# First node-rows phase: degree factor folded into the layer-norm scale, step order and load gating rearranged, step-length and slowdown constants of the stagger planner retuned

A Trainium2 kernel in raw Bass, reviewed for correctness before it was run.

## The reference

~~~python
import numpy as np
import jax
import jax.numpy as jnp
def _softmax(x, axis=-1):
    return jax.nn.softmax(x, axis=axis)
def _gelu(x):
    return jax.nn.gelu(x, approximate=True)
def _silu(x):
    return jax.nn.silu(x)
def _sigmoid(x):
    return jax.nn.sigmoid(x)
def _layernorm(x, axis=-1, eps=1e-05):
    m = jnp.mean(x, axis=axis, keepdims=True)
    v = jnp.var(x, axis=axis, keepdims=True)
    return (x - m) / jnp.sqrt(v + eps)
def _scatter_add(tgt, idx, src, axis=0):
    return tgt.at[idx].add(src)
def _segment_sum(src, seg, n):
    return jax.ops.segment_sum(src, seg, n)
kernel_name = 'mk_gnn_preln_d4_gnn_r64_d8da99'
def setup_inputs(seed: int=0):
    np.random.seed(seed)
    _w = jnp.asarray
    def _rec_inputs():
        import jax
        import jax.numpy as jnp
        _gk = jax.random.key(seed)
        x = -0.000202 + 1 * jax.random.normal(jax.random.fold_in(_gk, 1), (100000, 128), jnp.float32)
        src = jax.random.randint(jax.random.fold_in(_gk, 2), (25000,), 0, 100000, jnp.int32)
        dst = jnp.minimum((100000 * jax.random.uniform(jax.random.fold_in(_gk, 3), (25000,)) ** 2.0).astype(jnp.int32), 99999)
        _o = jnp.argsort(dst, stable=True)
        src = src[_o]
        dst = dst[_o]
        edge_attr_2 = -0.000414295 + 0.999828 * jax.random.normal(jax.random.fold_in(_gk, 11), (25000, 2), jnp.float32)
        edge_weight = jax.random.uniform(jax.random.fold_in(_gk, 13), (25000,), jnp.float32, 0.0, 0.999999)
        return (x, src, dst, edge_attr_2, edge_weight)
    x, src, dst, edge_attr_2, edge_weight = _rec_inputs()
    def _L0_gnn_setup():
        import jax, jax.numpy as jnp
        import numpy as np
        N_NODES = 50000
        N_EDGES = 25000
        D_FEAT = 128
        key = jax.random.key(seed)
        k1, k2, k3 = jax.random.split(key, 3)
        x = jax.random.normal(k1, (N_NODES, D_FEAT), dtype=jnp.float32)
        edge_index = jax.random.randint(k2, (2, N_EDGES), 0, N_NODES, dtype=jnp.int64)
        edge_attr = jax.random.uniform(k3, (N_EDGES,), dtype=jnp.float32)
        return {'x': x, 'edge_index': edge_index, 'edge_attr': edge_attr}
    _L0_gnn_all = _L0_gnn_setup()
    _L0_gnn_in = {k: v for k, v in _L0_gnn_all.items() if k in ()}
    del _L0_gnn_all
    def _L1_gnn_setup():
        import jax, jax.numpy as jnp
        import numpy as np
        N_NODES = 100000
        N_EDGES = 25000
        D_IN = 128
        D_HID = 128
        def _sage_conv(x, src, dst, W_l, W_r, b, num_nodes):
            msgs = x[src]
            agg = jax.ops.segment_sum(msgs, dst, num_segments=num_nodes)
            deg = jax.ops.segment_sum(jnp.ones((src.shape[0],), x.dtype), dst, num_segments=num_nodes)
            agg = agg / jnp.maximum(deg, 1.0)[:, None]
            return agg @ W_l.T + b + x @ W_r.T
        key = jax.random.key(seed)
        ks = jax.random.split(key, 8)
        s = 1.0 / np.sqrt(D_IN)
        return {'x': jax.random.normal(ks[0], (N_NODES, D_IN), dtype=jnp.float32), 'edge_index': jax.random.randint(ks[1], (2, N_EDGES), 0, N_NODES, dtype=jnp.int64), 'W1_l': jax.random.uniform(ks[2], (D_HID, D_IN), jnp.float32, -s, s), 'W1_r': jax.random.uniform(ks[3], (D_HID, D_IN), jnp.float32, -s, s), 'b1': jnp.zeros((D_HID,), jnp.float32), 'W2_l': jax.random.uniform(ks[4], (D_HID, D_HID), jnp.float32, -s, s), 'W2_r': jax.random.uniform(ks[5], (D_HID, D_HID), jnp.float32, -s, s), 'b2': jnp.zeros((D_HID,), jnp.float32)}
    _L1_gnn_all = _L1_gnn_setup()
    _L1_gnn_in = {k: v for k, v in _L1_gnn_all.items() if k in ('W1_l', 'W1_r', 'b1', 'W2_l', 'W2_r', 'b2')}
    del _L1_gnn_all
    def _L2_gnn_setup():
        import jax, jax.numpy as jnp
        import numpy as np
        N_NODES = 50000
        N_EDGES = 12500
        IN_DIM = 128
        OUT_DIM = 128
        EDGE_DIM = 2
        LN_EPS = 1e-05
        key = jax.random.key(seed)
        ks = jax.random.split(key, 8)
        s = lambda fan_in: 1.0 / np.sqrt(fan_in)
        x = jax.random.normal(ks[0], (N_NODES, IN_DIM), dtype=jnp.float32)
        edge_attr = jax.random.normal(ks[1], (N_EDGES, EDGE_DIM), dtype=jnp.float32)
        mW1 = jax.random.normal(ks[2], (2 * IN_DIM + EDGE_DIM, OUT_DIM), dtype=jnp.float32) * s(2 * IN_DIM + EDGE_DIM)
        mb1 = jnp.zeros((OUT_DIM,), jnp.float32)
        mW2 = jax.random.normal(ks[3], (OUT_DIM, OUT_DIM), dtype=jnp.float32) * s(OUT_DIM)
        mb2 = jnp.zeros((OUT_DIM,), jnp.float32)
        uW1 = jax.random.normal(ks[4], (IN_DIM + OUT_DIM, OUT_DIM), dtype=jnp.float32) * s(IN_DIM + OUT_DIM)
        ub1 = jnp.zeros((OUT_DIM,), jnp.float32)
        uW2 = jax.random.normal(ks[5], (OUT_DIM, OUT_DIM), dtype=jnp.float32) * s(OUT_DIM)
        ub2 = jnp.zeros((OUT_DIM,), jnp.float32)
        gamma = jnp.ones((OUT_DIM,), jnp.float32)
        beta = jnp.zeros((OUT_DIM,), jnp.float32)
        edge_index = jax.random.randint(ks[6], (2, N_EDGES), 0, N_NODES, dtype=jnp.int64 if jax.config.jax_enable_x64 else jnp.int32)
        return {'x': x, 'edge_attr': edge_attr, 'mW1': mW1, 'mb1': mb1, 'mW2': mW2, 'mb2': mb2, 'uW1': uW1, 'ub1': ub1, 'uW2': uW2, 'ub2': ub2, 'gamma': gamma, 'beta': beta, 'edge_index': edge_index}
    _L2_gnn_all = _L2_gnn_setup()
    _L2_gnn_in = {k: v for k, v in _L2_gnn_all.items() if k in ('mW1', 'mb1', 'mW2', 'mb2', 'uW1', 'ub1', 'uW2', 'ub2', 'gamma', 'beta')}
    del _L2_gnn_all
    def _L3_gnn_setup():
        import jax, jax.numpy as jnp
        import numpy as np
        N_NODES = 50000
        N_EDGES = 12500
        D = 128
        key = jax.random.key(seed)
        ks = jax.random.split(key, 6)
        x = jax.random.normal(ks[0], (N_NODES, D), dtype=jnp.float32)
        edge_index = jax.random.randint(ks[1], (2, N_EDGES), 0, N_NODES, dtype=jnp.int64)
        s = 1.0 / np.sqrt(D)
        W_self = jax.random.uniform(ks[2], (D, D), jnp.float32, -s, s)
        b_self = jax.random.uniform(ks[3], (D,), jnp.float32, -s, s)
        W_neighbor = jax.random.uniform(ks[4], (D, D), jnp.float32, -s, s)
        b_neighbor = jax.random.uniform(ks[5], (D,), jnp.float32, -s, s)
        return {'x': x, 'edge_index': edge_index, 'W_self': W_self, 'b_self': b_self, 'W_neighbor': W_neighbor, 'b_neighbor': b_neighbor}
    _L3_gnn_all = _L3_gnn_setup()
    _L3_gnn_in = {k: v for k, v in _L3_gnn_all.items() if k in ('W_self', 'b_self', 'W_neighbor', 'b_neighbor')}
    del _L3_gnn_all
    return {'x': x, 'src': src, 'dst': dst, 'edge_attr_2': edge_attr_2, 'edge_weight': edge_weight, 'L1_gnn_W1_l': _L1_gnn_in['W1_l'], 'L1_gnn_W1_r': _L1_gnn_in['W1_r'], 'L1_gnn_b1': _L1_gnn_in['b1'], 'L1_gnn_W2_l': _L1_gnn_in['W2_l'], 'L1_gnn_W2_r': _L1_gnn_in['W2_r'], 'L1_gnn_b2': _L1_gnn_in['b2'], 'L2_gnn_mW1': _L2_gnn_in['mW1'], 'L2_gnn_mb1': _L2_gnn_in['mb1'], 'L2_gnn_mW2': _L2_gnn_in['mW2'], 'L2_gnn_mb2': _L2_gnn_in['mb2'], 'L2_gnn_uW1': _L2_gnn_in['uW1'], 'L2_gnn_ub1': _L2_gnn_in['ub1'], 'L2_gnn_uW2': _L2_gnn_in['uW2'], 'L2_gnn_ub2': _L2_gnn_in['ub2'], 'L2_gnn_gamma': _L2_gnn_in['gamma'], 'L2_gnn_beta': _L2_gnn_in['beta'], 'L3_gnn_W_self': _L3_gnn_in['W_self'], 'L3_gnn_b_self': _L3_gnn_in['b_self'], 'L3_gnn_W_neighbor': _L3_gnn_in['W_neighbor'], 'L3_gnn_b_neighbor': _L3_gnn_in['b_neighbor']}
def reference(x, src, dst, edge_attr_2, edge_weight, L1_gnn_W1_l, L1_gnn_W1_r, L1_gnn_b1, L1_gnn_W2_l, L1_gnn_W2_r, L1_gnn_b2, L2_gnn_mW1, L2_gnn_mb1, L2_gnn_mW2, L2_gnn_mb2, L2_gnn_uW1, L2_gnn_ub1, L2_gnn_uW2, L2_gnn_ub2, L2_gnn_gamma, L2_gnn_beta, L3_gnn_W_self, L3_gnn_b_self, L3_gnn_W_neighbor, L3_gnn_b_neighbor):
    import jax
    import jax.numpy as jnp
    def _L0_gnn_ref(x, edge_index, edge_attr):
        import jax, jax.numpy as jnp
        import numpy as np
        N_NODES = 50000
        N_EDGES = 25000
        D_FEAT = 128
        row, col = (edge_index[0], edge_index[1])
        num_nodes = x.shape[0]
        deg = jax.ops.segment_sum(jnp.ones_like(edge_attr), row, num_segments=num_nodes)
        deg_inv_sqrt = jnp.where(deg > 0, deg ** (-0.5), 0.0)
        w = deg_inv_sqrt[row] * edge_attr * deg_inv_sqrt[col]
        w = jnp.where(row == col, 0.0, w)
        agg = jax.ops.segment_sum(w[:, None] * x[col], row, num_segments=num_nodes)
        out = agg + (deg_inv_sqrt * deg_inv_sqrt)[:, None] * x
        return out
    def _L1_gnn_ref(x, edge_index, W1_l, W1_r, b1, W2_l, W2_r, b2):
        import jax, jax.numpy as jnp
        import numpy as np
        N_NODES = 100000
        N_EDGES = 25000
        D_IN = 128
        D_HID = 128
        def _sage_conv(x, src, dst, W_l, W_r, b, num_nodes):
            msgs = x[src]
            agg = jax.ops.segment_sum(msgs, dst, num_segments=num_nodes)
            deg = jax.ops.segment_sum(jnp.ones((src.shape[0],), x.dtype), dst, num_segments=num_nodes)
            agg = agg / jnp.maximum(deg, 1.0)[:, None]
            return agg @ W_l.T + b + x @ W_r.T
        src, dst = (edge_index[0], edge_index[1])
        n = x.shape[0]
        h = jax.nn.relu(_sage_conv(x, src, dst, W1_l, W1_r, b1, n))
        h = jax.nn.relu(_sage_conv(h, src, dst, W2_l, W2_r, b2, n))
        return h
    def _L2_gnn_ref(x, edge_attr, mW1, mb1, mW2, mb2, uW1, ub1, uW2, ub2, gamma, beta, edge_index):
        import jax, jax.numpy as jnp
        import numpy as np
        N_NODES = 50000
        N_EDGES = 12500
        IN_DIM = 128
        OUT_DIM = 128
        EDGE_DIM = 2
        LN_EPS = 1e-05
        num_nodes = x.shape[0]
        src, dst = (edge_index[0], edge_index[1])
        msg_in = jnp.concatenate([x[src], x[dst], edge_attr], axis=-1)
        msgs = jnp.maximum(msg_in @ mW1 + mb1, 0.0) @ mW2 + mb2
        agg = jax.ops.segment_sum(msgs, dst, num_segments=num_nodes)
        cnt = jax.ops.segment_sum(jnp.ones((dst.shape[0],), x.dtype), dst, num_segments=num_nodes)
        agg = agg / jnp.clip(cnt, 1.0)[:, None]
        upd_in = jnp.concatenate([x, agg], axis=-1)
        upd = jnp.maximum(upd_in @ uW1 + ub1, 0.0) @ uW2 + ub2
        upd = upd + x
        mu = jnp.mean(upd, axis=-1, keepdims=True)
        var = jnp.mean(jnp.square(upd - mu), axis=-1, keepdims=True)
        return (upd - mu) * jax.lax.rsqrt(var + LN_EPS) * gamma + beta
    def _L3_gnn_ref(x, edge_index, W_self, b_self, W_neighbor, b_neighbor):
        import jax, jax.numpy as jnp
        import numpy as np
        N_NODES = 50000
        N_EDGES = 12500
        D = 128
        num_nodes = x.shape[0]
        src = edge_index[0]
        dst = edge_index[1]
        gathered = x[dst]
        seg_sum = jax.ops.segment_sum(gathered, src, num_segments=num_nodes)
        counts = jax.ops.segment_sum(jnp.ones_like(src, dtype=x.dtype), src, num_segments=num_nodes)
        mean = seg_sum / jnp.maximum(counts, 1.0)[:, None]
        x_self = x @ W_self.T + b_self
        neigh = mean @ W_neighbor.T + b_neighbor
        neigh = jnp.where((counts > 0)[:, None], neigh, 0.0)
        return jax.nn.relu(x_self + neigh)
    edge_index = jnp.stack([src, dst])
    h = jnp.maximum(_layernorm(x, axis=-1), 0.0)
    x = x + _L0_gnn_ref(h, edge_index, edge_weight)
    h = jnp.maximum(_layernorm(x, axis=-1), 0.0)
    x = x + _L1_gnn_ref(h, edge_index, L1_gnn_W1_l, L1_gnn_W1_r, L1_gnn_b1, L1_gnn_W2_l, L1_gnn_W2_r, L1_gnn_b2)
    h = jnp.maximum(_layernorm(x, axis=-1), 0.0)
    x = x + _L2_gnn_ref(h, edge_attr_2, L2_gnn_mW1, L2_gnn_mb1, L2_gnn_mW2, L2_gnn_mb2, L2_gnn_uW1, L2_gnn_ub1, L2_gnn_uW2, L2_gnn_ub2, L2_gnn_gamma, L2_gnn_beta, edge_index)
    h = jnp.maximum(_layernorm(x, axis=-1), 0.0)
    x = x + _L3_gnn_ref(h, edge_index, L3_gnn_W_self, L3_gnn_b_self, L3_gnn_W_neighbor, L3_gnn_b_neighbor)
    return x
_drawn_inputs = setup_inputs
def setup_inputs(seed=0):
    import zlib
    import numpy as np
    out = dict(_drawn_inputs(seed))
    spreads = {'L1_gnn_b1': (0.0, 0.295),
     'L1_gnn_b2': (0.0, 0.1),
     'L2_gnn_mb1': (0.0, 0.8),
     'L2_gnn_mb2': (0.0, 0.552),
     'L2_gnn_ub1': (0.0, 0.1),
     'L2_gnn_ub2': (0.0, 0.1),
     'L2_gnn_gamma': (1.0, 0.2),
     'L2_gnn_beta': (0.0, 0.1)}
    factors = {'edge_attr_2': 7.258, 'L3_gnn_b_self': 3.343, 'L3_gnn_b_neighbor': 6.151}
    for name, (base, spread) in spreads.items():
        noise = np.random.default_rng([zlib.crc32(name.encode()), seed]).standard_normal(out[name].shape)
        drawn = base * np.exp(spread * noise) if base else spread * noise
        out[name] = jnp.asarray(drawn.astype(out[name].dtype))
    for name, factor in factors.items():
        out[name] = (out[name] * factor).astype(out[name].dtype)
    return out
~~~

## The kernel before

This version passed the check below.

Parts that the change does not touch are left out, as marked.

~~~python
import concourse.bass as bass
from concourse import mybir
from concourse.bass import DynSlice
from contextlib import ExitStack
F32, I32 = mybir.dt.float32, mybir.dt.int32
BF16, F16 = mybir.dt.bfloat16, mybir.dt.float16
ALU = mybir.AluOpType
ACT = mybir.ActivationFunctionType
N, E, D = 100000, 25000, 128
P = 128
T = 4
CH = P * T
G = 5
NCH = -(-E // (G * CH)) * G
EP = NCH * CH
PAD = EP - E
HIQ = -(-(N + PAD) // (P * P))
NT = HIQ * P * P
DUMP = -(-(N + PAD) // P) * P
R = -(-(DUMP + CH) // (P * NCH)) * P * NCH
ZR = R // (P * NCH)
S = 2
GF = 8
GD = 8
EPS = 1e-5
C_DIS, C_INVS, C_INVD, C_IND = range(4)
G_SRC, G_DST, G_SRC3, G_DSTC = range(4)
A_SRC3, A_DST3, A_DST, A_SRC = range(4)
F_KEYS, F_KEYD, F_W, F_INVD, F_INVS = range(5)
def blocks(streams):
    return -(-N // (CH * streams))
def stream_base(c, streams=GD):
    return c * (N - blocks(streams) * CH) // (streams - 1)
VECTOR, SCALAR, TENSOR, GPSIMD = "vector", "scalar", "tensor", "gpsimd"
LENGTH = {"stats": (VECTOR, 810), "mean_var": (VECTOR, 300), "std": (SCALAR, 190), "rstd": (VECTOR, 94),
          "shift": (VECTOR, 73), "norm": (SCALAR, 1550), "h1_norm": (VECTOR, 1030), "square": (VECTOR, 70), "first": (VECTOR, 1050),
          "hidden": (TENSOR, 2600), "eaT": (VECTOR, 200), "match": (VECTOR, 1830), "combine": (TENSOR, 3400)}
LENGTH.update({n: (SCALAR, 500) for n in ("hT", "uhT", "h3T", "gT", "srcT", "dstT", "keep")})
LENGTH.update({n: (SCALAR, 570) for n in ("relu", "relu_u", "relu_d", "relu_m")})
LENGTH.update({n: (VECTOR, 600) for n in ("plus", "x2", "res", "gamma", "addx", "plus4", "out", "plus_s", "x2s",
                                          "plus_d", "x2d", "msg", "sumT", "beta")})
LENGTH.update({n: (TENSOR, 430) for n in ("turn", "turn_u", "turn3", "turn_g", "turn_s", "turn_d", "turn_e")})
LENGTH.update({n: (TENSOR, 1300) for n in ("mix", "mix_u", "mix_u2", "mix3", "mix_d", "message")})
LENGTH.update({n: (TENSOR, 870) for n in ("apply", "mix_s", "mix2_d")})
LENGTH.update({"mix2": (TENSOR, 1750), "turn_ea": (TENSOR, 110)})
LOAD = "load"
LENGTH["load"] = (LOAD, 5000)
HANDOFF = {LOAD: 0, VECTOR: 150, SCALAR: 300, TENSOR: 220, GPSIMD: 180}
def play(steps, streams, count, pick, slow=1.0):
    free, ready, starts = {}, [0] * streams, {}
    for i, n, c in pick(lambda n, c: max(ready[c], free.get(steps[n][0], 0)), ready, count):
        eng, length, beside = steps[n]
        length *= slow if eng == TENSOR else 1.0
        starts[i, n, c] = now = max(ready[c], free.get(eng, 0))
        if eng != LOAD:
            free[eng] = now + length
        ready[c] = now + length + HANDOFF[eng]
        if beside:
            free[GPSIMD] = max(free.get(GPSIMD, 0), now + length) + beside
    return starts
def stagger(order, streams, elsewhere=None, beside=None):
    steps = []
    for name in order:
        eng, length = (elsewhere or {}).get(name) or LENGTH.get(name) or LENGTH[name.split("_", 1)[1]]
        steps.append((eng, length, (beside or {}).get(name, 0)))
    size, best = len(order), None
    for apart in (0, 1000, 2000, 3000, 5000, 7000, 9000):
        def first_ready(start_of, ready, count):
            ready[:] = [c * apart for c in range(streams)]
            at = [0] * streams
            while min(at) < count * size:
                c = min((c for c in range(streams) if at[c] < count * size),
                        key=lambda c: (start_of(at[c] % size, c), ready[c], c))
                yield at[c] // size, at[c] % size, c
                at[c] += 1
        starts = play(steps, streams, 16, first_ready)
        for r in range(3, 12):
            begin = starts[r, 0, 0]
            period = (starts[15, 0, 0] - begin) / (15 - r)
            plan = []
            for c in range(streams):
                for n in range(size):
                    late, slot = divmod(starts[r, n, c] - begin, period)
                    plan.append((slot, int(late), c, n, order[n]))
            plan.sort()
            if (max(p[1] for p in plan) > 1 or min(p[1] for p in plan) < 0
                    or any(starts[r, size - 1, c] >= starts[r, 0, c] + period for c in range(streams))):
                continue
            ends = [starts[r, size - 1, c] for c in range(streams)]
            if order[-1] == "keep" and (ends != sorted(ends) or ends[-1] >= ends[0] + period):
                continue
            def planned(start_of, ready, count):
                for i in range(count + 1):
                    for _, late, c, n, _ in plan:
                        if 0 <= i - late < count:
                            yield i - late, n, c
            length = 0
            for slow in (1.0, 1.3):
                trial = play(steps, streams, 12, planned, slow)
                length += max(trial[11, size - 1, c] for c in range(streams)) - max(trial[5, size - 1, c] for c in range(streams))
            if best is None or length < best[0]:
                best = (length, plan)
    return best[1]
def rounds(eng, step, plan, n):
    def one_round(i, head=True, tail=True):
        for _, late, c, _, name in plan:
            if late == 0 and head:
                step(name, i, c)
            if late == 1 and tail:
                step(name, i - 1, c)
    one_round(0, tail=False)
    with eng.Fori(1, n - 1) as i:
        one_round(i)
    one_round(n - 1)
    one_round(n, head=False)
def tiles(f):
    for t in range(T):
        last = f(t)
    return last
def counter(order):
    return lambda i, step, n=len(order): i * n + (order + ["end"]).index(step) + 1
def start(eng, *sems):
    for s in sems:
        eng.sem_inc(s, 1)
LN = ["stats", "mean_var", "std", "rstd", "shift", "norm"]
def ln(prefix):
    return [prefix + s for s in LN]
def wait_alone(eng, ticks, sem, value):
    eng.wait_ge(sem, value)
    eng.sem_inc(ticks, 1)
class Norm:
    def __init__(self, sb, name, ticks):
        self.ticks = ticks
        self.st = sb(name + "_stats", [P, T, 6], F32)
        self.mv = sb(name + "_mean_var", [P, T, 2], F32)
        self.sd = sb(name + "_std", [P, T], F32)
        self.rs = sb(name + "_rstd", [P, T], F32)
        self.sh = sb(name + "_shift", [P, T], F32)
def norm_vector(nc, dve, done, at, i, pre, name, b, x):
    if name == pre + "stats":
        dve.wait_ge(done, at(i, name))
        tiles(lambda t: nc.vector.bn_stats(b.st[:, t, :], x[:, t, :])).then_inc(done, 1)
    if name == pre + "mean_var":
        wait_alone(dve, b.ticks, done, at(i, name))
        tiles(lambda t: nc.vector.bn_aggr(b.mv[:, t, :], b.st[:, t, :])).then_inc(done, 1)
    if name == pre + "rstd":
        dve.wait_ge(done, at(i, name))
        nc.vector.reciprocal(b.rs[:, :], b.sd[:, :]).then_inc(done, 1)
    if name == pre + "shift":
        dve.wait_ge(done, at(i, name))
        nc.vector.scalar_tensor_tensor(out=b.sh[:, :], in0=b.mv[:, :, 0], scalar=-1.0, in1=b.rs[:, :],
                                       op0=ALU.mult, op1=ALU.mult).then_inc(done, 1)
def norm_scalar(nc, act, done, at, i, pre, name, b, eps, out, x, func):
    if name == pre + "std":
        act.wait_ge(done, at(i, name))
        nc.scalar.activation(b.sd[:, :], b.mv[:, :, 1], ACT.Sqrt, bias=eps).then_inc(done, 1)
    if name == pre + "norm":
        act.wait_ge(done, at(i, name))
        tiles(lambda t: nc.scalar.activation(out[:, t, :], x[:, t, :], func,
                                             bias=b.sh[:, t:t + 1], scale=b.rs[:, t:t + 1])).then_inc(done, 1)
def transpose4(nc, ps, x, ident):
    return tiles(lambda t: nc.tensor.transpose(ps[:, t * P:(t + 1) * P], x[:, t, :], ident))
def rows_matmul(nc, ps, pairs, bias=None):
    for t in range(T):
# ... lines 165 to 171 left out
def columns_plus(nc, ps, w, xT, rows, ident):
    nc.tensor.matmul(ps[:, :], w, xT[:, :], start=True, stop=False)
    return tiles(lambda t: nc.tensor.matmul(ps[:, t * P:(t + 1) * P], rows[:, t, :], ident, is_transpose=True,
                                            start=False, stop=(t == T - 1)))
def combine_rows(nc, ps, same, msg):
# ... lines 177 to 181 left out
def combine_columns(nc, ps, same, msg):
    return tiles(lambda b: nc.tensor.matmul(ps[:, :], msg[:, b, :], same[:, b, :], start=(b == 0), stop=(b == T - 1)))
def apply_columns(nc, ps, sumT, w):
    return tiles(lambda a: nc.tensor.matmul(ps[:, a * P:(a + 1) * P], sumT[:, a:CH:T], w, start=True, stop=True))
class Tables:
    def __init__(self, nc):
        def dram(name, shape, dt):
            return nc.dram_tensor(name, shape, dt, kind="Internal").ap()
# ... lines 190 to 221 left out
def setup_phase(nc, k, tb, inp, hist):
    with ExitStack() as ctx:
        def sb(name, shape, dt):
            return ctx.enter_context(nc.sbuf_tensor(name, shape, dt))
        def sem(name):
            return ctx.enter_context(nc.semaphore(name))
# ... lines 228 to 252 left out
        tps = ctx.enter_context(nc.psum_tensor("tps", [P, 2, 512], F32))
# ... lines 254 to 435 left out
def small_table_phase(nc, tb, hist):
    with ExitStack() as ctx:
        def sb(name, shape, dt):
            return ctx.enter_context(nc.sbuf_tensor(name, shape, dt))
        W = HIQ * P
# ... lines 441 to 445 left out
        step = ctx.enter_context(nc.semaphore("table_step"))
        stored = ctx.enter_context(nc.semaphore("table_stored"))
        block = ctx.enter_context(nc.Block())
        @block.vector
        def _(dve):
# ... lines 451 to 458 left out
            dve.wait_ge(step, 3)
            nc.vector.tensor_tensor(val[:, :, C_DIS], rroot[:, :], val[:, :, C_IND], ALU.mult).then_inc(step, 1)
        @block.scalar
        def _(act):
# ... lines 463 to 473 left out
def add_rows(pool, table, rows, idx, signal, offset=0):
    for t in range(T):
        pool.indirect_dma_start(table, bass.IndirectOffsetOnAxis(ap=idx[:, t:t + 1], axis=0), rows[:, t, :], None,
                                element_offset=offset, compute_op=ALU.add).then_inc(signal, 16)
def phase_tools(ctx, nc, phase):
    sems = []
    def finish():
        nc.clear_and_free_semaphores(sems)
        nc.all_engine_barrier()
    ctx.callback(finish)
    def sb(name, shape, dt):
        return ctx.enter_context(nc.sbuf_tensor(f"{phase}_{name}", shape, dt))
    def sem(name):
        sems.append(nc.alloc_semaphore(f"{phase}_{name}"))
        return sems[-1]
    def banks(name, n):
        return [ctx.enter_context(nc.psum_tensor(f"{phase}_{name}{c}", [P, 512], F32)) for c in range(n)]
    return sb, sem, banks
def chunk_rows(table, i, c):
    return table[DynSlice(i * G + c, 1)].rearrange("c p f -> p c f")
def flat(x):
    return x.rearrange("p t f -> p (t f)")
def first_rows_phase(nc, k, tb, inp):
    with ExitStack() as ctx:
        sb, sem, _ = phase_tools(ctx, nc, "first")
        C = range(GF)
        NB = blocks(GF)
        x = [sb(f"x{c}", [P, T, D], F32) for c in C]
        h = [sb(f"h{c}", [P, T, D], F32) for c in C]
        y = [sb(f"y{c}", [P, T, D], F32) for c in C]
        deg = [sb(f"deg{c}", [P, T, 4], F32) for c in C]
        dis2 = [sb(f"dis2{c}", [P, T], F32) for c in C]
        b = [Norm(sb, f"n{c}", k.ticks) for c in C]
        loaded = [sem(f"loaded{c}") for c in C]
        stored = [sem(f"stored{c}") for c in C]
        done = [sem(f"done{c}") for c in C]
        L = range(G)
        all_idx = sb("all_idx", [P, NCH, 16], I32)
        all_ew = sb("all_ew", [P, NCH, T], F32)
        all_ends = sb("all_ends", [P, NCH, 2, T, 4], F32)
        rec = sb("rec", [P, NCH, 5, T], F32)
        neq = sb("neq", [P, NCH, T], F32)
        prod = sb("prod", [P, 2, NCH, T], F32)
        idx = [sb(f"idx{c}", [P, 2 * T], I32) for c in L]
        ends = [sb(f"ends{c}", [P, 2, T, 4], F32) for c in L]
        all_in, copied, rec_out, weighed = sem("all_in"), sem("copied"), sem("rec_out"), sem("weighed")
        idx_set = [sem(f"idx_set{c}") for c in L]
        ends_in = [sem(f"ends_in{c}") for c in L]
        block = ctx.enter_context(nc.Block())
        order = ln("x_") + ["square", "first"]
        at = counter(order)
        plan = stagger(["load"] + order, GF)
        ER = NCH // G
        @block.sync
        def _(sp):
            def load(i, c):
                rows = DynSlice(i * CH + stream_base(c, GF), CH)
                sp.wait_ge(done[c], at(i, "x_stats"))
                sp.dma_start(x[c][:, :, :], inp["x"][rows, :].rearrange("(p t) f -> p t f", t=T)).then_inc(loaded[c], 16)
                sp.dma_start(deg[c][:, :, :], tb.small[rows, :].rearrange("(p t) k -> p t k", t=T)).then_inc(loaded[c], 16)
            def step(name, i, c):
                if name == "load":
                    load(i, c)
                if name == "first":
                    rows = DynSlice(i * CH + stream_base(c, GF), CH)
                    sp.wait_ge(done[c], at(i, "end"))
                    sp.dma_start(tb.node3[rows, 0, :].rearrange("(p t) f -> p t f", t=T), y[c][:, :, :]).then_inc(stored[c], 16)
            sp.dma_start(all_idx[:, :, :], tb.rec_g.rearrange("c p k -> p c k")).then_inc(all_in, 16)
            sp.dma_start(all_ew[:, :, :], tb.ew.rearrange("(c p t) -> p c t", p=P, t=T)).then_inc(all_in, 16)
            rounds(sp, step, plan, NB)
            sp.wait_ge(weighed, 4)
            sp.dma_start(tb.rec_f.rearrange("c p f -> p c f"), rec[:, :, :, :].rearrange("p c a t -> p c (a t)")).then_inc(rec_out, 16)
            sp.wait_ge(rec_out, 16)
            for c in C:
                sp.wait_ge(stored[c], NB * 16 + 1)
        @block.scalar
        def _(act):
            def step(name, i, c):
                norm_scalar(nc, act, done[c], at, i, "x_", name, b[c], k.eps[:, :], h[c], x[c], ACT.Relu)
            rounds(act, step, plan, NB)
        @block.vector
        def _(dve):
            start(dve, *done, *stored)
            def edge_weights():
                dve.wait_ge(all_in, 32)
                dve.wait_ge(copied, NCH)
                for n, a in ((0, F_KEYS), (1, F_KEYD)):
                    nc.vector.tensor_copy(rec[:, :, a, :], all_idx[:, :, n * T:(n + 1) * T])
                nc.vector.tensor_copy(rec[:, :, F_INVD, :], all_ends[:, :, 1, :, C_INVD])
                nc.vector.tensor_copy(rec[:, :, F_INVS, :], all_ends[:, :, 0, :, C_INVS])
                nc.vector.tensor_tensor(prod[:, 0, :, :], all_ends[:, :, 0, :, C_DIS], all_ew[:, :, :], ALU.mult).then_inc(weighed, 1)
                dve.wait_ge(weighed, 1)
                nc.vector.tensor_tensor(neq[:, :, :], rec[:, :, F_KEYS, :], rec[:, :, F_KEYD, :], ALU.not_equal).then_inc(weighed, 1)
                nc.vector.tensor_tensor(prod[:, 1, :, :], prod[:, 0, :, :], all_ends[:, :, 1, :, C_DIS], ALU.mult).then_inc(weighed, 1)
                dve.wait_ge(weighed, 3)
                nc.vector.tensor_tensor(rec[:, :, F_W, :], prod[:, 1, :, :], neq[:, :, :], ALU.mult).then_inc(weighed, 1)
            def step(name, i, c):
                if name == "x_stats":
                    dve.wait_ge(loaded[c], (i + 1) * 32)
                norm_vector(nc, dve, done[c], at, i, "x_", name, b[c], x[c])
                if name == "square":
                    dve.wait_ge(done[c], at(i, "square"))
                    nc.vector.tensor_tensor(dis2[c][:, :], deg[c][:, :, C_DIS], deg[c][:, :, C_DIS], ALU.mult).then_inc(done[c], 1)
                if name == "first":
                    dve.wait_ge(stored[c], i * 16 + 1)
                    dve.wait_ge(done[c], at(i, "first"))
                    tiles(lambda t: nc.vector.scalar_tensor_tensor(
                        out=y[c][:, t, :], in0=h[c][:, t, :], scalar=dis2[c][:, t:t + 1], in1=x[c][:, t, :],
                        op0=ALU.mult, op1=ALU.add)).then_inc(done[c], 1)
            rounds(dve, step, plan, NB)
            edge_weights()
        @block.gpsimd
        def _(pool):
            def look_up(i, c):
                nc.gpsimd.tensor_copy(idx[c][:, :].unsqueeze(1), all_idx[:, DynSlice(i * G + c, 1), 0:2 * T]).then_inc(idx_set[c], 1)
                wait_alone(pool, k.ticks, idx_set[c], i + 1)
                for n in range(2):
                    for t in range(T):
                        gather(pool, ends[c][:, n, t, :], tb.small, idx[c], n * T + t, ends_in[c])
            def keep(i, c):
                pool.wait_ge(ends_in[c], (i + 1) * 2 * T * 16)
                nc.gpsimd.tensor_copy(all_ends[:, DynSlice(i * G + c, 1), :, :, :].rearrange("p c n t k -> p (c n t k)"),
                                      ends[c][:, :, :, :].rearrange("p n t k -> p (n t k)")).then_inc(copied, 1)
            pool.wait_ge(all_in, 32)
            for c in L:
                look_up(0, c)
            with pool.Fori(1, ER) as i:
                for c in L:
                    keep(i - 1, c)
                    pool.wait_ge(copied, (i - 1) * G + c + 1)
                    look_up(i, c)
            for c in L:
                keep(ER - 1, c)
        @block.tensor
        def _(pe):
            pass
class Filling:
    def __init__(self, sb, sem, columns, row=None):
        self.zero = sb("zero", [P, D], F32) if row is None else None
        self.row = self.zero[:, :] if row is None else row
        self.zero_set, self.filled = sem("zero_set"), sem("filled")
        self.pieces = columns.rearrange("(c p b) f -> c p b f", p=P, b=ZR)
    def prepare(self, nc):
        if self.zero is not None:
            nc.gpsimd.memset(self.zero[:, :], 0.0).then_inc(self.zero_set, 1)
    def wait_prepared(self, eng):
        if self.zero is not None:
            eng.wait_ge(self.zero_set, 1)
    def piece(self, eng, i, c):
        to = self.pieces[DynSlice(i * G + c, 1)].rearrange("c p b f -> (c p) b f")
        eng.dma_start(to, self.row.unsqueeze(1).to_broadcast([P, ZR, D])).then_inc(self.filled, 16)
class EdgeSide:
    def __init__(self, sb, sem):
        L = range(G)
# ... lines 628 to 647 left out
def match_keys(nc, dve, e, at, i, c, key, weight):
    dve.wait_ge(e.rec_in[c], (i + 1) * 32)
    dve.wait_ge(e.done[c], at(i, "match"))
    tiles(lambda b: nc.vector.tensor_scalar(e.same[c][:, b, :], e.krow[c][:, :], e.rec[c][:, key, b:b + 1],
                                            e.rec[c][:, weight, b:b + 1], ALU.is_equal, ALU.mult)).then_inc(e.done[c], 1)
def keep_sums(nc, act, e, tb, at, i, c, ps):
    act.wait_ge(e.turns, i * G + c + 1)
    act.dma_start(e.aidx[c][:, :].unsqueeze(1), chunk_rows(tb.rec_a, i, c)).then_inc(e.aidx_in[c], 16)
    act.wait_ge(e.done[c], at(i, "keep"))
    nc.scalar.activation(flat(e.comb[c][:, :, :]), ps[:, :], ACT.Copy).then_inc(e.done[c], 1)
def start_edge_side(dve, e, *sems):
    start(dve, *e.done, *sems)
# ... lines 660 to 679 left out
def gcn_phase(nc, k, tb, inp, first):
    with ExitStack() as ctx:
        sb, sem, banks = phase_tools(ctx, nc, "gcn" if first else "sage1")
        L = range(G)
        e = EdgeSide(sb, sem)
# ... lines 685 to 688 left out
        kept = [sem(f"kept{c}") for c in L]
        filling = Filling(sb, sem, tb.node3[:, 2, :], k.b12[:, 1, :]) if first else Filling(sb, sem, tb.sum3)
        p0 = banks("p", G)
        block = ctx.enter_context(nc.Block())
# ... lines 693 to 695 left out
        RD = NCH // G
# ... lines 697 to 701 left out
        def _(sp):
            def step(name, i, c):
# ... lines 704 to 706 left out
                if name == "match" and not first:
                    sp.wait_ge(e.done[c], at(i, "match"))
                    sp.dma_start(chunk_rows(tb.x1s, i, c), flat(x[c][:, :, :]).unsqueeze(1)).then_inc(kept[c], 16)
                    sp.dma_start(chunk_rows(tb.h1s, i, c), flat(h[c][:, :, :]).unsqueeze(1)).then_inc(kept[c], 16)
                if name == "combine" and not is_last(i):
                    sp.wait_ge(e.done[c], at(i, "combine"))
# ... lines 713 to 759 left out
        def _(pe):
            def step(name, i, c):
                if name == "combine":
                    pe.wait_ge(e.done[c], at(i, "combine"))
                    (combine_rows if first else combine_columns)(nc, p0[c], e.same[c], h[c]).then_inc(e.done[c], 1)
                if name == "apply":
                    pe.wait_ge(e.done[c], at(i, "apply"))
                    apply_columns(nc, p0[c], sumT[c], k.wT[:, 0, :]).then_inc(e.done[c], 1)
            rounds(pe, step, plan, RD)
def sage2_phase(nc, k, tb):
    with ExitStack() as ctx:
        sb, sem, banks = phase_tools(ctx, nc, "sage2")
        L = range(G)
# ... lines 773 to 785 left out
        RD = NCH // G
        rows3 = tb.node3.rearrange("r k f -> (r k) f")
        @block.sync
        def _(sp):
            def load_h(i, c):
                sp.dma_start(flat(h[c][:, :, :]).unsqueeze(1), chunk_rows(tb.h1s, i, c)).then_inc(h_in[c], 16)
            def step(name, i, c):
                if name == "mix" and not is_last(i):
# ... lines 794 to 797 left out
                if name == "match":
                    sp.wait_ge(e.done[c], at(i, "match"))
                    sp.dma_start(chunk_rows(tb.g1s, i, c), flat(g[c][:, :, :]).unsqueeze(1)).then_inc(kept[c], 16)
                if name == "combine" and not is_last(i):
                    sp.wait_ge(e.done[c], at(i, "combine"))
# ... lines 803 to 821 left out
        def _(dve):
            def step(name, i, c):
                if name == "plus":
                    dve.wait_ge(kept[c], i * 16 + 1)
                    dve.wait_ge(e.gathered[c], (i + 1) * T * 16)
                    dve.wait_ge(e.done[c], at(i, "plus"))
                    nc.vector.tensor_tensor(flat(g[c][:, :, :]), p0[c][:, :], flat(a[c][:, :, :]), ALU.add).then_inc(e.done[c], 1)
                if name == "match":
                    match_keys(nc, dve, e, at, i, c, F_KEYD, F_INVD)
# ... lines 831 to 836 left out
        def _(act):
            def step(name, i, c):
# ... lines 839 to 841 left out
                if name == "relu":
                    act.wait_ge(e.done[c], at(i, "relu"))
                    nc.scalar.activation(flat(g[c][:, :, :]), flat(g[c][:, :, :]), ACT.Relu).then_inc(e.done[c], 1)
                if name == "match":
                    filling.piece(act, i, c)
# ... lines 847 to 868 left out
def edge_mlp_phase(nc, k, tb):
    with ExitStack() as ctx:
        sb, sem, banks = phase_tools(ctx, nc, "mlp")
        L = range(G)
# ... lines 873 to 892 left out
        RD = NCH // G
# ... lines 894 to 896 left out
        def _(sp):
            def load_side(i, c):
                sp.dma_start(flat(gs[c][:, :, :]).unsqueeze(1), chunk_rows(tb.g1s, i, c)).then_inc(side_in[c], 16)
                sp.dma_start(flat(xs[c][:, :, :]).unsqueeze(1), chunk_rows(tb.x1s, i, c)).then_inc(side_in[c], 16)
            def load_ea(i, c):
                sp.dma_start(ea[c][:, 0:2 * T].unsqueeze(1),
                             chunk_rows(tb.ea.rearrange("(c p t) k -> c p (t k)", p=P, t=T), i, c)).then_inc(ea_in[c], 16)
            def step(name, i, c):
# ... lines 905 to 909 left out
                if name == "turn_e":
                    sp.wait_ge(e.done[c], at(i, "turn_e"))
                    sp.dma_start(chunk_rows(tb.x2d, i, c), flat(x2d[c][:, :, :]).unsqueeze(1)).then_inc(kept[c], 16)
                    sp.dma_start(chunk_rows(tb.h2d, i, c), flat(h2d[c][:, :, :]).unsqueeze(1)).then_inc(kept[c], 16)
                if name == "combine" and not is_last(i):
                    sp.wait_ge(e.done[c], at(i, "combine"))
# ... lines 916 to 941 left out
        def _(dve):
            def step(name, i, c):
                if name == "plus_s":
                    dve.wait_ge(e.gathered[c], (i + 1) * 2 * T * 16)
                    dve.wait_ge(e.done[c], at(i, "plus_s"))
                    nc.vector.tensor_tensor(flat(v[c][:, :, :]), p0[c][:, :], flat(a2[c][:, :, :]), ALU.add).then_inc(e.done[c], 1)
                if name == "x2s":
                    dve.wait_ge(e.done[c], at(i, "x2s"))
                    nc.vector.scalar_tensor_tensor(out=flat(v[c][:, :, :]), in0=flat(v[c][:, :, :]), scalar=0.0,
                                                   in1=flat(xs[c][:, :, :]), op0=ALU.max, op1=ALU.add).then_inc(e.done[c], 1)
                norm_vector(nc, dve, e.done[c], at, i, "s_", name, b[c], v[c])
                norm_vector(nc, dve, e.done[c], at, i, "d_", name, b[c], w3[c][:, :, 0:D])
                if name == "plus_d":
                    dve.wait_ge(kept[c], i * 32 + 1)
                    dve.wait_ge(e.done[c], at(i, "plus_d"))
                    nc.vector.tensor_tensor(x2d[c][:, :, :], p0[c][:, :].rearrange("p (t f) -> p t f", f=D),
                                            w3[c][:, :, 2 * D:3 * D], ALU.add).then_inc(e.done[c], 1)
                if name == "x2d":
                    dve.wait_ge(e.done[c], at(i, "x2d"))
                    nc.vector.scalar_tensor_tensor(out=x2d[c][:, :, :], in0=x2d[c][:, :, :], scalar=0.0,
                                                   in1=w3[c][:, :, 0:D], op0=ALU.max, op1=ALU.add).then_inc(e.done[c], 1)
                norm_vector(nc, dve, e.done[c], at, i, "e_", name, b[c], x2d[c])
                if name == "eaT":
                    dve.wait_ge(e.done[c], at(i, "eaT"))
                    nc.vector.tensor_copy(eaT[c][:, :], p0[c][:, 0:P]).then_inc(e.done[c], 1)
                if name == "msg":
                    dve.wait_ge(e.done[c], at(i, "msg"))
                    nc.vector.tensor_copy(flat(v[c][:, :, :]), p0[c][:, :]).then_inc(e.done[c], 1)
                if name == "match":
                    match_keys(nc, dve, e, at, i, c, F_KEYD, F_INVD)
# ... lines 972 to 996 left out
        def _(pe):
            def step(name, i, c):
# ... lines 999 to 1027 left out
                if name == "message":
                    pe.wait_ge(e.done[c], at(i, "message"))
                    rows_matmul(nc, p0[c], [(col[c], k.wD[:, 2, :])],
                                (lambda t: k.ones[:, :], k.brow[:, 0, :])).then_inc(e.done[c], 1)
                if name == "combine":
                    pe.wait_ge(e.done[c], at(i, "combine"))
# ... lines 1034 to 1038 left out
def update_matmuls(nc, pe, k, done, at, i, name, h2, s3, hT, uT, pa, pb):
# ... lines 1040 to 1045 left out
    if name == "mix_u2":
        pe.wait_ge(done, at(i, "mix_u2"))
        rows_matmul(nc, pa, [(uT, k.wD[:, 5, :])], (lambda t: k.ones[:, :], k.brow[:, 1, :])).then_inc(done, 1)
def update_scalar(nc, act, k, done, at, i, name, hT, uT, pa, pb):
    if name == "uhT":
# ... lines 1051 to 1055 left out
def update_vector(nc, dve, k, done, at, i, name, pa, h2, y, x2b):
    if name == "res":
        dve.wait_ge(done, at(i, "res"))
        nc.vector.tensor_tensor(flat(y[:, :, :]), pa[:, :], flat(h2[:, :, :]), ALU.add).then_inc(done, 1)
    if name == "gamma":
        dve.wait_ge(done, at(i, "gamma"))
        nc.vector.tensor_tensor(y[:, :, :], y[:, :, :], k.gamma[:, :].unsqueeze(1).to_broadcast([P, T, D]), ALU.mult).then_inc(done, 1)
    if name == "addx":
        dve.wait_ge(done, at(i, "addx"))
        nc.vector.tensor_tensor(flat(y[:, :, :]), flat(y[:, :, :]), flat(x2b[:, :, :]), ALU.add).then_inc(done, 1)
UPDATE = ["turn_u", "uhT", "mix_u", "relu_u", "mix_u2", "res"] + ln("t_") + ["gamma", "addx"]
def mean_phase(nc, k, tb):
    with ExitStack() as ctx:
        sb, sem, banks = phase_tools(ctx, nc, "mean")
        L = range(G)
# ... lines 1071 to 1082 left out
        RD = NCH // G
        @block.sync
        def _(sp):
            def load_side(i, c):
                sp.dma_start(flat(x2[c][:, :, :]).unsqueeze(1), chunk_rows(tb.x2d, i, c)).then_inc(side_in[c], 16)
                sp.dma_start(flat(h2[c][:, :, :]).unsqueeze(1), chunk_rows(tb.h2d, i, c)).then_inc(side_in[c], 16)
            def step(name, i, c):
                if name == "t_stats" and not is_last(i):
# ... lines 1091 to 1113 left out
        def _(dve):
            def step(name, i, c):
                if name == "beta":
                    dve.wait_ge(side_in[c], (i + 1) * 32)
                    dve.wait_ge(e.done[c], at(i, "beta"))
                    nc.vector.tensor_tensor(x2[c][:, :, :], x2[c][:, :, :], k.beta[:, :].unsqueeze(1).to_broadcast([P, T, D]),
                                            ALU.add).then_inc(e.done[c], 1)
                update_vector(nc, dve, k, e.done[c], at, i, name, p0[c], h2[c], y[c], x2[c])
                norm_vector(nc, dve, e.done[c], at, i, "t_", name, b[c], y[c])
# ... lines 1123 to 1154 left out
def node_phase(nc, k, tb, out):
    with ExitStack() as ctx:
        sb, sem, banks = phase_tools(ctx, nc, "node")
        C = range(GD)
        NB = blocks(GD)
# ... lines 1160 to 1214 left out
        def _(pool):
# ... lines 1216 to 1222 left out
            def step(name, i, c):
                if name == "beta":
                    pool.wait_ge(done[c], at(i, "beta"))
                    nc.gpsimd.tensor_tensor(x2b[c][:, :, :], x2[c][:, :, :], k.beta[:, :].unsqueeze(1).to_broadcast([P, T, D]),
                                            ALU.add).then_inc(done[c], 1)
                if name == "gamma":
                    pool.wait_ge(done[c], at(i, "gamma"))
                    nc.gpsimd.tensor_tensor(y[c][:, :, :], y[c][:, :, :], k.gamma[:, :].unsqueeze(1).to_broadcast([P, T, D]),
                                            ALU.mult).then_inc(done[c], 1)
                if name == "addx":
                    pool.wait_ge(done[c], at(i, "addx"))
                    nc.gpsimd.tensor_tensor(flat(y[c][:, :, :]), flat(y[c][:, :, :]), flat(x2b[c][:, :, :]),
                                            ALU.add).then_inc(done[c], 1)
            rounds(pool, step, plan, NB)
        @block.vector
        def _(dve):
            def step(name, i, c):
# ... lines 1240 to 1242 left out
                if name == "h1_norm":
                    dve.wait_ge(done[c], at(i, "h1_norm"))
                    tiles(lambda t: nc.vector.tensor_scalar(h[c][:, t, :], w3[c][:, t, 0:D], b[c].rs[:, t:t + 1],
                                                            b[c].sh[:, t:t + 1], ALU.mult, ALU.add)).then_inc(done[c], 1)
                norm_vector(nc, dve, done[c], at, i, "h2_", name, b[c], x2[c])
                if name == "res":
# ... lines 1249 to 1251 left out
                if name == "plus4":
                    dve.wait_ge(s4_in[c], (i + 1) * 32)
                    dve.wait_ge(done[c], at(i, "plus4"))
                    nc.vector.tensor_tensor(flat(o[c][:, :, :]), pa[c][:, :], flat(s4[c][:, :, :]), ALU.add).then_inc(done[c], 1)
                if name == "x2":
                    dve.wait_ge(stored[c], i * 16 + 1)
                    dve.wait_ge(done[c], at(i, "x2"))
                    nc.vector.scalar_tensor_tensor(out=x2[c][:, :, :], in0=pa[c][:, :].rearrange("p (t f) -> p t f", f=D), scalar=0.0,
                                                   in1=w3[c][:, :, 0:D], op0=ALU.max, op1=ALU.add).then_inc(done[c], 1)
                if name == "out":
                    dve.wait_ge(done[c], at(i, "out"))
                    nc.vector.scalar_tensor_tensor(out=flat(o[c][:, :, :]), in0=flat(o[c][:, :, :]), scalar=0.0,
                                                   in1=flat(y[c][:, :, :]), op0=ALU.max, op1=ALU.add).then_inc(done[c], 1)
            start(dve, *done, *stored)
            rounds(dve, step, plan, NB)
# ... lines 1267 to 1283 left out
        def _(pe):
            def step(name, i, c):
# ... lines 1286 to 1302 left out
                if name == "mix3":
                    pe.wait_ge(s4_in[c], (i + 1) * 32)
                    pe.wait_ge(done[c], at(i, "mix3"))
                    rows_matmul(nc, pa[c], [(hT[c], k.wT[:, 4, :])],
                                (lambda t: ind[c][:, t:CH:T], k.brow[:, 2, :])).then_inc(done[c], 1)
            rounds(pe, step, plan, NB)
def gnn_program(nc, inp, out):
    tb = Tables(nc)
    with ExitStack() as ctx:
        k = Consts(lambda name, shape, dt: ctx.enter_context(nc.sbuf_tensor(name, shape, dt)),
                   ctx.enter_context(nc.semaphore("ticks")))
        with nc.psum_tensor("hist", [P, 2, 1024], F32) as hist:
# ... lines 1315 to 1323 left out
_INS = ["x", "src", "dst", "edge_attr_2", "edge_weight", "L1_gnn_W1_l", "L1_gnn_W1_r", "L1_gnn_b1", "L1_gnn_W2_l",
# ... lines 1325 to 1327 left out
def kernel(**inputs):
# ... lines 1329 to 1334 left out
    for name in _INS:
        a = _np.ascontiguousarray(inputs[name])
        arrays["in_" + name] = a
        inp[name] = nc.dram_tensor("in_" + name, a.shape, _mybir.dt.from_np(a.dtype), kind="ExternalInput").ap()
    out = nc.dram_tensor("out_0", (N, D), F32, kind="ExternalOutput").ap()
# ... lines 1340 to 1343 left out
~~~

## The change

The first phase writes `x + dis² * relu(layernorm(x))` for every node. Because `dis²` is never negative, it can be multiplied into the per-row reciprocal deviation before the shift is formed. ScalarE's Relu then yields the scaled row directly, and four per-tile vector instructions become one 512-wide add. The step order becomes square, statistics, scale, shift, norm, first; the planner's lengths follow, and the slower tensor trial uses 1.15 instead of 1.3.

~~~diff
--- before.py
+++ after.py
@@ -32,9 +32,9 @@
 def stream_base(c, streams=GD):
     return c * (N - blocks(streams) * CH) // (streams - 1)
 VECTOR, SCALAR, TENSOR, GPSIMD = "vector", "scalar", "tensor", "gpsimd"
 LENGTH = {"stats": (VECTOR, 810), "mean_var": (VECTOR, 300), "std": (SCALAR, 190), "rstd": (VECTOR, 94),
-          "shift": (VECTOR, 73), "norm": (SCALAR, 1550), "h1_norm": (VECTOR, 1030), "square": (VECTOR, 70), "first": (VECTOR, 1050),
+          "shift": (VECTOR, 73), "norm": (SCALAR, 1550), "h1_norm": (VECTOR, 1030), "square": (VECTOR, 73), "scale": (VECTOR, 73), "first": (VECTOR, 600),
           "hidden": (TENSOR, 2600), "eaT": (VECTOR, 200), "match": (VECTOR, 1830), "combine": (TENSOR, 3400)}
 LENGTH.update({n: (SCALAR, 500) for n in ("hT", "uhT", "h3T", "gT", "srcT", "dstT", "keep")})
 LENGTH.update({n: (SCALAR, 570) for n in ("relu", "relu_u", "relu_d", "relu_m")})
 LENGTH.update({n: (VECTOR, 600) for n in ("plus", "x2", "res", "gamma", "addx", "plus4", "out", "plus_s", "x2s",
@@ -94,9 +94,9 @@
                     for _, late, c, n, _ in plan:
                         if 0 <= i - late < count:
                             yield i - late, n, c
             length = 0
-            for slow in (1.0, 1.3):
+            for slow in (1.0, 1.15):
                 trial = play(steps, streams, 12, planned, slow)
                 length += max(trial[11, size - 1, c] for c in range(streams)) - max(trial[5, size - 1, c] for c in range(streams))
             if best is None or length < best[0]:
                 best = (length, plan)
@@ -519,17 +519,17 @@
         all_in, copied, rec_out, weighed = sem("all_in"), sem("copied"), sem("rec_out"), sem("weighed")
         idx_set = [sem(f"idx_set{c}") for c in L]
         ends_in = [sem(f"ends_in{c}") for c in L]
         block = ctx.enter_context(nc.Block())
-        order = ln("x_") + ["square", "first"]
+        order = ["square"] + ln("x_")[:4] + ["scale"] + ln("x_")[4:] + ["first"]
         at = counter(order)
         plan = stagger(["load"] + order, GF)
         ER = NCH // G
         @block.sync
         def _(sp):
             def load(i, c):
                 rows = DynSlice(i * CH + stream_base(c, GF), CH)
-                sp.wait_ge(done[c], at(i, "x_stats"))
+                sp.wait_ge(done[c], at(i, "square"))
                 sp.dma_start(x[c][:, :, :], inp["x"][rows, :].rearrange("(p t) f -> p t f", t=T)).then_inc(loaded[c], 16)
                 sp.dma_start(deg[c][:, :, :], tb.small[rows, :].rearrange("(p t) k -> p t k", t=T)).then_inc(loaded[c], 16)
             def step(name, i, c):
                 if name == "load":
@@ -567,20 +567,21 @@
                 nc.vector.tensor_tensor(prod[:, 1, :, :], prod[:, 0, :, :], all_ends[:, :, 1, :, C_DIS], ALU.mult).then_inc(weighed, 1)
                 dve.wait_ge(weighed, 3)
                 nc.vector.tensor_tensor(rec[:, :, F_W, :], prod[:, 1, :, :], neq[:, :, :], ALU.mult).then_inc(weighed, 1)
             def step(name, i, c):
-                if name == "x_stats":
-                    dve.wait_ge(loaded[c], (i + 1) * 32)
                 norm_vector(nc, dve, done[c], at, i, "x_", name, b[c], x[c])
                 if name == "square":
+                    dve.wait_ge(loaded[c], (i + 1) * 32)
                     dve.wait_ge(done[c], at(i, "square"))
                     nc.vector.tensor_tensor(dis2[c][:, :], deg[c][:, :, C_DIS], deg[c][:, :, C_DIS], ALU.mult).then_inc(done[c], 1)
+                if name == "scale":
+                    dve.wait_ge(done[c], at(i, "scale"))
+                    nc.vector.tensor_tensor(b[c].rs[:, :], b[c].rs[:, :], dis2[c][:, :], ALU.mult).then_inc(done[c], 1)
                 if name == "first":
                     dve.wait_ge(stored[c], i * 16 + 1)
                     dve.wait_ge(done[c], at(i, "first"))
-                    tiles(lambda t: nc.vector.scalar_tensor_tensor(
-                        out=y[c][:, t, :], in0=h[c][:, t, :], scalar=dis2[c][:, t:t + 1], in1=x[c][:, t, :],
-                        op0=ALU.mult, op1=ALU.add)).then_inc(done[c], 1)
+                    nc.vector.tensor_tensor(flat(y[c][:, :, :]), flat(h[c][:, :, :]), flat(x[c][:, :, :]),
+                                            ALU.add).then_inc(done[c], 1)
             rounds(dve, step, plan, NB)
             edge_weights()
         @block.gpsimd
         def _(pool):
~~~

## The check

The check is the build for the chip, then a run in the instruction-level simulator with its race detector on. The run must end, and the outputs must be finite and agree with the reference within bounds. The ways it can end:

A. it passes
B. a data race: two accesses to the same memory (SBUF, PSUM or DRAM) that nothing orders, a PSUM bank conflict among them
C. a semaphore race: a wait that different increments can meet, or an increment or clear that is not ordered with a wait and can change what the wait sees
D. deadlock or hang: instructions wait on each other for ever, whether the build finds the cycle, the simulator stops, or the run times out
E. NaN or inf turns up in an output or on the way
F. wrong values: finite, but they differ from the reference by more than the check allows
G. a read of memory that was never written or still holds another tile's data, or an access out of bounds
H. the build refuses the kernel: no space, an operand or instruction that the hardware rules do not allow, or a check of the builder such as low-precision accumulation
I. the chip stops the program with an error

## The review, before the run

**Step counter.** The new order is square, x_stats, x_mean_var, x_std, x_rstd, scale, x_shift, x_norm, first: nine steps, so `at(i, s)` is 9i + index + 1. `start(dve, *done, *stored)` gives the initial 1, and each step waits for its own value and increments once. `at(i, "end")` equals `at(i+1, "square")`. With `blocks(8)` = 25 rounds, `done[c]` ends at 226. No step is missing on any engine: seven are on VectorE, and `std` and `norm` are on ScalarE.

**x and deg.** SP now waits `done[c]` at `at(i, "square")` before loading. That value is reached only after `first` of round i-1, the last reader of `x`. It also covers `norm` (reads `x`) and `square` (reads `deg`). At i = 0 the wait is for 1, which `start` supplies. The `loaded[c]` wait for 32(i+1) moved to `square`, now the first consumer. Only this round's two DMAs can complete that count, because the next pair needs `first(i)`. `x_stats` and `first` follow on the same engine. ScalarE's `norm` is ordered through `done`, whose increments come after VectorE saw `loaded`.

**rs, dis2, sh.** `scale` updates `b[c].rs` in place. It waits on `done` for `rstd`'s increment, and `shift` waits for `scale`'s. This wait is needed even on one engine, since the Trainium skill's VectorE page says its pipeline drain does not make read-after-write safe. `dis2` is written by `square` and read by `scale` five chained steps later. The next `square` comes after `first`. The next `rstd` cannot overwrite `rs` before `norm` has read it.

**y and stored.** `first` still waits `stored[c]` for 16i + 1, and SP stores after `at(i, "end")`. The final wait of 25·16 + 1 = 401 matches 25 stores plus the start. Adjacent streams overlap by at most 12800 - 12457 = 343 rows. A stream's round-24 store comes long after VectorE waited for its neighbour's round-0 store, so those writes stay ordered, and their values agree.

**Algebra.** `sh = -mean * rs * dis²`, and the activation computes `relu(rs*dis²*x + sh)`, which is `dis² * relu(LN)` for `dis² >= 0`. A node of degree zero gives scale 0 and shift ±0, so `y = x`. `h` has no reader besides `first`. The change in rounding is a few fp32 ulps.

**Shapes.** `scale` works on [128, 4] operands. `flat` turns [128, 4, 128] into [128, 512] for all three operands of `first`. All are fp32 in SBUF and start at partition 0.

**Planner, first phase.** Names resolve: "scale" has its own `LENGTH` entry and the `x_` names split to known ones. `best` must not stay None.
- Vector work is 2023 per stream, 16184 over eight streams; scalar work is 13920.
- A lone stream takes about 10413, so VectorE sets the period.
- The picker is first-come with equal lengths, so streams do not overtake one another and stream 0 begins each round.
- With `apart` 0 or 1000 the spread stays under a period, so `late` stays 0 or 1.
- The last step starts 750 before the next load can, which leaves margin in the period test.

**Planner, other phases.** The 1.15 factor only chooses among plans that already pass the filters. The filters keep each stream's steps in order and keep `keep` sorted by stream, which is what `e.turns` needs. A different plan may be chosen, but data is protected by `done`, `kept`, `gathered` and similar semaphores.

**SP order.** An SP item waits for VectorE items at or before its own place in the plan. A VectorE item waits for earlier SP items, so no cycle forms.

**Least trust.** The re-chosen plans in the edge phases deserve the least, because the Pool code there is not shown and its fixed stream order meets a possibly new interleaving. The sorted-`keep` filter answers the cycle that could be constructed from the visible code.

A 88%, B 3%, C 1%, D 3%, E 1%, F 2%, G 0.5%, H 1%, I 0.5%

Forecast: A

## The result

The version passed the check.

## Which parts matter

Each of these was run through the same check:

- the change without its part at lines 531 to 531 (from `sp.wait_ge(done[c], at(i, "x_stats"))`) of the kernel before: deadlocked ("DeadlockException: Deadlock detected! / simulate(): machine quiescent with 17 timeline(s) still parked — deadlock: /   core 0 I-1036: parked on SemWait { wait: SyncWait { sync_type: semaphore, id: 125, ant_name: Some("first_loaded0"), wait_mode: sem_ge_imm, wait_value: Some(32), wait_reg: None }, receive_overhead_ns: 11 }")
- the change without its part at lines 571 to 577 (from `if name == "x_stats":`) of the kernel before: read memory that it had not written, or went out of bounds ("RuntimeError: Attempt to read data for sbuf tensor first_deg0 (id: 77) accessed memory that's potentially conflicting with /   - hi0 (line 225, ")
- the change without its part at lines 580 to 582 (from `tiles(lambda t: nc.vector.scalar_tensor_tensor(`) of the kernel before: passed the check

## Why

**Load gate.** The new order has nine steps, so `at(i, "square")` is 9i + 1 and `at(i, "x_stats")` is 9i + 2. SP now waits `sp.wait_ge(done[c], at(i, "square"))`. At i = 0 that is 1, which `start(dve, *done, *stored)` supplies. For later i it is `at(i-1, "end")`, reached only after `first` of trip i-1, the last reader of `x[c]`.

The run that kept the old line shows the slip. SP's `load` for trip 0 then waits for `done[0]` to reach 2 before its two `dma_start` calls. On VectorE, `square` of trip 0 would raise the count from 1 to 2, but first it waits for `loaded[0]` to reach 32. SP waits for `square`, and `square` waits for SP's loads. The simulator reported the VectorE half: a wait on `first_loaded0` for 32.

**First reader of the load.** `square` reads `deg[c]` and now runs before the statistics, so it holds `dve.wait_ge(loaded[c], (i + 1) * 32)`. `x_stats` and `first` follow on VectorE, and `norm` is ordered through `done[c]`. The run without lines 571 to 577 left that wait on `x_stats`. `square` of trip 0 then needed only the initial 1 in `done[c]` and read before its load. The tool named `first_deg0`, with bytes in conflict with `hi0`, a tensor of another phase.

That reverted part also contains the `scale` block. Without it no instruction raises `done[c]` for that step, so `x_shift` would have waited for ever. The read failed first, so this second break was not run on its own.

**rs in place.** `rstd` writes `b[c].rs`, `scale` multiplies it in place, and `shift` and `norm` read it. Each waits for its own value of `done[c]`, which the step before it raises. Dropping the wait in `scale` would leave a same-engine read after write unordered; not run.

**Value.** With `rs` scaled by `dis2`, the shift is scaled too, and Relu of the sum equals `dis2` times the old `h`, since `dis2` is a square and never negative. `first` then needs only an add.

Here the check decides little. With the old lines 580 to 582 kept, `first` multiplies by `dis2` a second time, and that version passed. Going by the reference, `dis2` is 1/deg, or 0 where deg is 0. A second factor changes nothing at degree 0 or 1. The 25000 sources are drawn uniformly from 100000 nodes, so degrees are about Poisson with mean 0.25, and only about 2.6 % of rows have degree 2 or more. At degree 2 the term becomes a quarter of `h` in place of a half. The bounds let that through. That `dis2` is applied exactly once rests on reading the code.

**y and stored.** `first` waits for `stored[c]` at 16i + 1, and SP stores after `at(i, "end")`. No reverted part touches these lines; they rest on the count and on the full version's pass.

**Planner.** The changed lengths and the factor 1.15 were not reverted alone. The pass shows that every call of `stagger` found a plan and that the kernel ran to the end, while semaphores order the data. Whether the new plans are faster is not shown.

## On a chip

Speed is left open: the step lengths and the 1.15 factor are constants in the code, and no timing is printed. The Trainium skill's SBUF page says that a VectorE instruction with two SBUF inputs contends with a GpSimd instruction that reads SBUF; the new 512-wide `first` has two such inputs beside Pool's copies, so its real length may differ from the planned 600.

## The review in hindsight

The forecast was right, and the deciding steps were the two about gating. The review noted that SP waits at `at(i, "square")`, with "At i = 0 the wait is for 1, which `start` supplies", and that the loaded wait "moved to `square`, now the first consumer". The runs with those parts reverted failed at exactly these two places, one by deadlock and one by reading `deg` too early.

The algebra section was correct, and it carried more weight than the review could know. The check also passed a version that applies `dis2` twice, so on this point the derivation is the evidence and the pass is not.

One step was stated rather than worked out: "With `apart` 0 or 1000 the spread stays under a period". It supports the claim that `best` is not None, but no spread was computed against the period of about 16184. The pass confirms only that some plan was found.

Naming the edge-phase plans as least trusted was reasonable, since the new factor may have changed them. The two versions that passed show no trouble there.

## What to carry to other kernels

When a step that reads loaded data moves to the front of a counted chain, and the load for a trip is gated on the chain's old first step of that trip, move with it both the producer's gate and the wait for the loaded data. Check that the gate is already met at trip 0 and that on later trips it is reached only after the buffer's last reader. One left behind gave a deadlock here, the other a read of memory not yet loaded. When a factor is folded into an earlier step, prove on paper that it is applied once: on inputs where the factor is nearly always 0 or 1, a doubled factor passed this check.
